# A change to a kernel

A Trainium2 kernel in raw Bass. Each change is traced through the code before it is run; then its result is given, and at the end why.

## The inputs

From the reference program:

~~~python
kernel_name = 'mk_cond_seq_d1_seqx_r4_96e6b1'
~~~

The reference program's inputs, by name, type and shape:

~~~text
x: float32 [8, 512, 256]
cond_1024: float32 [8, 256]
L0_cond_Wc: float32 [256, 1536]
L0_cond_bc: float32 [1536]
L0_cond_Wq: float32 [256, 256]
L0_cond_bq: float32 [256]
L0_cond_Wk: float32 [256, 256]
L0_cond_bk: float32 [256]
L0_cond_Wv: float32 [256, 256]
L0_cond_bv: float32 [256]
L0_cond_Wo: float32 [256, 256]
L0_cond_bo: float32 [256]
L0_cond_W1: float32 [256, 1024]
L0_cond_b1: float32 [1024]
L0_cond_W2: float32 [1024, 256]
L0_cond_b2: float32 [256]
~~~

## The kernel

This version passes the check below. Parts that the changes do not touch are left out, as marked.

~~~python
from contextlib import ExitStack
import concourse.bass as bass
from concourse import mybir
F32 = mybir.dt.float32
F32R = mybir.dt.float32r
BF16 = mybir.dt.bfloat16
ALU = mybir.AluOpType
ACT = mybir.ActivationFunctionType
AXX = mybir.AxisListType.X
NB, S, H = 8, 512, 256
NH, DH = 16, 16
MLP = 4 * H
P = 128
KC = H // P
TT = S // P
JT = MLP // P
NSLOT = 6
PART_AT = ((0, 1, 2), (2, 1, 0))
SLOT_RUNS = (((0, 0, 3), (3, 0, 2), (5, 0, 1)), ((0, 0, 3), (3, 1, 2), (5, 2, 1)))
MROW = NSLOT * DH
KROWS = MROW + 2
G = 4
NG = NH // G
STEPS = NG * TT
EPS = 1e-5
QK_BANKS = (4, 5, 2, 3)
C_BLOCKS = (1, 0) + (3,) * (STEPS - 4) + (4, 4)
TURN_BLOCKS, QK_BLOCKS, V_BLOCKS = (1, 1), (0, 1, 0, 1), (0, 1, 0, 1)
UP_BLOCKS, DOWN_BLOCKS = (1, 1, 1), (2, 2, 2, 2, 2, 0, 0, 0)
assert sum(map(sum, (C_BLOCKS, TURN_BLOCKS, QK_BLOCKS, V_BLOCKS, UP_BLOCKS, DOWN_BLOCKS))) == NH * TT
HALF, EXTRA = NH * TT // 2, 8
OLD_BLOCKS = (4,) * 6 + (0,) * (STEPS - 6)
NEW_BLOCKS = (0,) * 6 + (4,) * (STEPS - 6)
OLD_TURN = 5
assert HALF + EXTRA + sum(OLD_BLOCKS) == NH * TT and OLD_TURN < STEPS // 2
WO_AT, LN2_AT, TURN_AT = 2, 5, 5
HB, HR = 2, 3
SH1, SC1, G1, SH2, SC2, G2 = range(6)
def dit_block(nc, x, c, Wc, bc, Wq, bq, Wk, bk, Wv, bv, Wo, bo, W1, b1, W2, b2, out,
              c6_scr, parts_scr, y_scr, r_scr):
    with ExitStack() as ctx:
        def sb(name, shape, dt=F32):
            return ctx.enter_context(nc.sbuf_tensor(name, shape, dt))
        def sem(name):
            return ctx.enter_context(nc.semaphore(name))
        ps = ctx.enter_context(nc.psum_tensor("ps", [P, 8, 512], F32))
        wqkvo = [sb(f"wqkvo_{n}", [P, 4, KC, H], F32R) for n in ("hi", "lo")]
        w1 = [sb(f"w1_{n}", [P, KC, MLP], F32R) for n in ("hi", "lo")]
        w2 = [sb(f"w2_{n}", [P, JT, H], F32R) for n in ("hi", "lo")]
        bo_b = sb("bo_b", [P, H])
        b2_b = sb("b2_b", [P, H])
        bias_t = sb("bias_t", [P, 3 * KC + JT])
# ... lines 53 to 55 left out
        ident = sb("ident", [P, P])
        mhalf = sb("mhalf", [P, TT])
        warm = sb("warm", [P, 2])
        mod = sb("mod", [P, 12, NB])
        xa = sb("xa", [P, TT, H])
# ... lines 61 to 70 left out
        kst = [sb(f"kst{n}", [P, NH, S], BF16) for n in (0, 1)]
        stage = qst[1][:].rearrange("p h s -> p (h s)").bitcast(F32).rearrange("p (n f) -> p n f", n=2)
        mlp_stage = kst[1][:].rearrange("p h s -> p (h s)").bitcast(F32)
        vaug = [sb(f"vaug{n}", [P, TT, NH, 2 * DH]) for n in (0, 1)]
        wc_half = [vaug[0][:].rearrange("p t h d -> p (t h d)")[:, 0:6 * H],
                   qst[0][:].rearrange("p h s -> p (h s)").bitcast(F32)[:, 0:6 * H]]
# ... lines 77 to 82 left out
        yc = sb("yc", [P, KC, S])
# ... lines 84 to 94 left out
        hh = sb("hh", [P, HR, S], F32R)
        hl = sb("hl", [P, HR, S], F32R)
        osb = xn[1]
        c_loaded, wc_loaded, bc_loaded, bias_loaded = sem("c_loaded"), sem("wc_loaded"), sem("bc_loaded"), sem("bias_loaded")
        wqkvo_loaded, wmlp_loaded, w_split = sem("wqkvo_loaded"), sem("wmlp_loaded"), sem("w_split")
        c6_written, warm_set = sem("c6_written"), sem("warm_set")
        const_set, ident_set, prep_dve, prep_pe, prep_act = (
            sem("const_set"), sem("ident_set"), sem("prep_dve"), sem("prep_pe"), sem("prep_act"))
        xa_loaded = sem("xa_loaded")
        xd_loaded = sem("xd_loaded")
        ga_loaded = sem("ga_loaded")
# ... lines 106 to 118 left out
        parts_written = [sem(f"parts_written_{w}{m}") for w in "qk" for m in range(KC)]
# ... lines 120 to 156 left out
        def schedule(step, engine):
            for i in (-2, -1, 0, 1):
                step(i, i % 2)
            with engine.Fori(2, 5, 2) as i:
                step(i, 0)
                step(i + 1, 1)
            for i in (6, 7, 8):
                step(i, i % 2)
        def runs(i, lag):
            return not isinstance(i, int) or 0 <= i + lag < NB
        def later(i, lag, n):
            return not isinstance(i, int) or i + lag >= n
        def final(b):
            return isinstance(b, int) and b == NB - 1
        def z_of(n, b):
            return rb if n == 1 and final(b) else z[n]
        def zh_of(n, b):
            return zh[0] if final(b) else zh[n]
        def zl_of(n, b):
            return zl[0] if final(b) else zl[n]
        def xn_of(n, b):
            return xd if n == 1 and final(b) else xn[n]
        def x1_of(b):
            return xa if final(b) else x1
        def c_blocks(i, s):
            return (OLD_BLOCKS[s], NEW_BLOCKS[s]) if isinstance(i, int) and i == 0 else (0, C_BLOCKS[s])
        def tail_blocks(i):
            new = NEW_BLOCKS if isinstance(i, int) and i == 0 else C_BLOCKS
            return NH * TT - sum(map(sum, (new, TURN_BLOCKS, QK_BLOCKS, V_BLOCKS)))
        def early(i):
            return isinstance(i, int) and i < 0
        block = ctx.enter_context(nc.Block())
        @block.sync
        def _(sp):
            sp.dma_start(stage[0:NB, 1, 0:H], c).then_inc(c_loaded, 16)
            for k in range(KC):
                sp.dma_start(wc_half[k], Wc[k * P:(k + 1) * P, :]).then_inc(wc_loaded, 16)
            sp.dma_start(xa[:], x[0].rearrange("(t p) f -> p t f", p=P)).then_inc(xa_loaded, 16)
            sp.dma_start(stage[0:NB, 1, 256:256 + 6 * H], bc.rearrange("(o f) -> o f", o=1).broadcast_to([NB, 6 * H]))\
                .then_inc(bc_loaded, 16)
            for n, w in enumerate((Wq, Wk, Wv, Wo)):
                sp.dma_start(stage[:, 0, n * 512:(n + 1) * 512].rearrange("p (c f) -> p c f", c=KC),
                             w.rearrange("(c p) f -> p c f", p=P)).then_inc(wqkvo_loaded, 16)
            at = 0
            for b, rows in ((bq, KC), (bk, KC), (bv, KC), (b1, JT)):
                sp.dma_start(stage[at:at + rows, 1, 1792:1920], b.rearrange("(c p) -> c p", p=P)).then_inc(bias_loaded, 16)
                at += rows
            sp.dma_start(mlp_stage[:, 0:2048].rearrange("p (c f) -> p c f", c=KC), W1.rearrange("(c p) f -> p c f", p=P))\
                .then_inc(wmlp_loaded, 16)
            sp.dma_start(mlp_stage[:, 2048:4096].rearrange("p (c f) -> p c f", c=JT), W2.rearrange("(c p) f -> p c f", p=P))\
                .then_inc(wmlp_loaded, 16)
            for d, b in ((bo_b, bo), (b2_b, b2)):
                sp.dma_start(d[:], b.rearrange("(o f) -> o f", o=1).broadcast_to([P, H])).then_inc(wmlp_loaded, 16)
            sp.wait_ge(prep_dve, 4)
            sp.dma_start(c6_scr[:], stage[0:NB, 1, 256:256 + 6 * H]).then_inc(c6_written, 16)
            def step(i, par):
                if runs(i, 2) and later(i, 2, 1) and not early(i) or early(i) and not later(i, 2, 1):
                    b = i + 3 if early(i) else i + 2
                    sp.wait_ge(tp_done[0], b)
                    sp.dma_start(xa[:], x[bass.ds(b, 1)].rearrange("o (t p) f -> p (o t) f", p=P)).then_inc(xa_loaded, 16)
                if runs(i, 0):
                    if later(i, 0, 1):
# ... lines 219 to 225 left out
                def load_maxima(stack, first, last, loaded):
                    for n in range(2):
                        sp.dma_start(stack[MROW + n:MROW + n + 1, first:last, :], mrow[0:last - first, n, :]).then_inc(loaded, 16)
# ... lines 229 to 241 left out
                def write_parts(b, j):
                    sp.wait_ge(part_l, 4 * b + j + 1)
                    for slot, part, n in SLOT_RUNS[j // 2]:
                        sp.dma_start(parts_scr[j, slot:slot + n].rearrange("n p s -> p n s"), parts[:, j, part:part + n, :])\
                            .then_inc(parts_written[j], 16)
                def load_stack(b, w, m):
                    stk = (qst, kst)[w][par]
                    sp.wait_ge(parts_written[2 * w + m], 48 * b + 48)
                    sp.dma_start(stk[0:MROW, 8 * m:8 * m + 8, :], parts_scr[2 * w + m].rearrange("n (d h) s -> (n d) h s", d=DH))\
                        .then_inc(stack_loaded[m], 16)
# ... lines 252 to 263 left out
                if runs(i, 0):
                    sp.wait_ge(r_written, 16 * i + 16)
                    for k in range(KC):
                        sp.dma_start(rb[:, k, :], r_scr[8 * k:8 * k + 8].unsqueeze(1).broadcast_to([8, DH, S])).then_inc(rb_loaded, 16)
                if runs(i, 2):
                    if early(i) and later(i, 2, 1):
                        sp.wait_ge(c6_written, 16)
                        sp.wait_ge(prep_pe, 4)
                        sp.wait_ge(w_split, 2)
                    load_stack(i + 2, 0, 0)
                    load_stack(i + 2, 0, 1)
                    if early(i) and later(i, 2, 1):
                        sp.wait_ge(const_set, 6)
                    load_stack(i + 2, 1, 0)
                    load_stack(i + 2, 1, 1)
                if early(i) and runs(i, 1):
# ... lines 280 to 290 left out
        def _(pool):
            pool.memset(ident[:], 0.0).then_inc(ident_set, 1)
            pool.wait_ge(ident_set, 1)
            pool.affine_select(out=ident[:], in_=ident[:], compare_op=ALU.not_equal, fill=1.0, base=0,
                               pattern=[[-1, P]], channel_multiplier=1).then_inc(ident_set, 1)
            pool.memset(warm[:], 0.0).then_inc(warm_set, 1)
            pool.memset(mhalf[:], -0.5).then_inc(const_set, 1)
            pool.wait_ge(const_set, 1)
            pool.memset(kst[0][MROW:KROWS, :, :], -1.0).then_inc(const_set, 1)
            pool.wait_ge(const_set, 2)
            pool.memset(vaug[1][:, :, :, DH:], 1.0).then_inc(const_set, 1)
            pool.wait_ge(const_set, 3)
            def mlp_weights():
                pool.wait_ge(w_split, 4)
                pool.tensor_tensor(w1[1][:].rearrange("p c f -> p (c f)"), mlp_stage[:, 0:2048],
                                   w1[0][:].rearrange("p c f -> p (c f)").bitcast(F32), ALU.subtract).then_inc(const_set, 1)
                pool.tensor_tensor(w2[1][:].rearrange("p c f -> p (c f)"), mlp_stage[:, 2048:4096],
                                   w2[0][:].rearrange("p c f -> p (c f)").bitcast(F32), ALU.subtract).then_inc(const_set, 1)
                pool.wait_ge(const_set, 6)
                pool.memset(kst[1][MROW:KROWS, :, :], -1.0).then_inc(const_set, 1)
            def norm(n, b):
                pool.wait_ge(stat_done[n], 3 * b + 3)
                pool.tensor_tensor(rstd[n][:], vare[n][:], mhalf[:], ALU.pow).then_inc(rstd_done[n], 1)
            def z_lo(n, b):
                pool.wait_ge(zh_done[n], 2 * b + 2)
                pool.tensor_tensor(zl[n][:], z[n][:], zh[n][:].bitcast(F32), ALU.subtract).then_inc(zl_done[n], 1)
            def step(i, par):
                if runs(i, -1) and not final(i - 1):
                    norm(1, i - 1)
                if runs(i, 2) and later(i, 2, 2):
                    norm(0, i + 2)
                if early(i) and not later(i, 2, 1):
                    norm(0, 0)
                    pool.wait_ge(prep_pe, 2)
                    pool.memset(vaug[0][:, :, :, DH:], 1.0).then_inc(const_set, 1)
                    norm(0, 1)
                def add_b2():
                    pool.wait_ge(gm_loaded, 16 * i)
                    pool.wait_ge(yh_done, i)
                    pool.wait_ge(yl_done, i)
                    pool.tensor_tensor(gbias, gm[:], b2_b[:], ALU.mult).then_inc(gb2_done, 1)
                    pool.wait_ge(gb2_done, i)
                    pool.wait_ge(xn_done[1], i)
                    pool.tensor_tensor(x1_of(i - 1)[:], x1_of(i - 1)[:], gbias.unsqueeze(1).broadcast_to([P, TT, H]),
                                       ALU.add).then_inc(x1g_done, 1)
                if runs(i, -1) and not final(i - 1):
                    add_b2()
                if runs(i, 0):
                    pool.wait_ge(ga_loaded, 16 * i + 16)
                    if later(i, 0, 1):
                        pool.wait_ge(x1g_done, i)
                    pool.tensor_tensor(gbias, ga[:], bo_b[:], ALU.mult).then_inc(gbo_done, 1)
                    pool.wait_ge(gbo_done, i + 1)
                    pool.wait_ge(xd_loaded, 16 * i + 16)
                    pool.tensor_tensor(xd[:], xd[:], gbias.unsqueeze(1).broadcast_to([P, TT, H]), ALU.add).then_inc(xg_done, 1)
                if runs(i, 2):
                    b = i + 2
                    for j in range(4):
                        if j == 2 and runs(i, -1):
                            z_lo(1, i - 1)
                        pool.wait_ge(part_m, 4 * b + j + 1)
                        pool.tensor_tensor(parts[:, j, PART_AT[j // 2][2], :], rest[:, j % 2, :], parts[:, j, 1, :], ALU.subtract).then_inc(part_l, 1)
                    if early(i) and later(i, 2, 1):
                        mlp_weights()
                if runs(i, -1):
                    b = i - 1
                    for j in range(JT):
                        pool.wait_ge(hh_done, JT * b + j + 1)
                        pool.tensor_tensor(hl[:, j % HR, :], hb[:, j % HB, :], hh[:, j % HR, :].bitcast(F32), ALU.subtract).then_inc(hl_done, 1)
                        if final(i) and j == LN2_AT:
                            norm(1, i)
                        if final(b) and j == JT // 2:
                            add_b2()
            schedule(step, pool)
        @block.scalar
        def _(act):
            act.wait_ge(warm_set, 1)
            act.wait_ge(prep_pe, 1)
            act.activation(z[0][:, 0, 0:KC * NB], ps[:, 0, 0:KC * NB], ACT.Exp, scale=-1.0).then_inc(prep_act, 1)
            def load_table(func):
                act.activation(warm[:, 1:2], warm[:, 0:1], func)
            def modulate(n, b, banks, shift, scale):
                act.wait_ge(tp_done[n], b + 1)
                if n == 1 and later(b, 3, 3) and (not isinstance(b, int) or b + 3 < NB):
                    act.wait_ge(zl_done[0], b + 4)
                if n == 0 and later(b, -4, 0):
                    act.wait_ge(hl_done, JT * (b - 3))
                if n == 1 and final(b):
                    act.wait_ge(yn_done, NB)
                elif n == 1 and later(b, -1, 0):
                    act.wait_ge(hl_done, JT * b)
                if n == 0 and later(b, 0, 1):
                    act.wait_ge(zl_done[0], b)
                for k in range(KC):
                    act.activation(z_of(n, b)[:, k, :], ps[:, banks + k, :], ACT.Identity, bias=mod[:, 2 * shift + k, bass.ds(b, 1)],
                                   scale=mod[:, 2 * scale + k, bass.ds(b, 1)]).then_inc(z_done[n], 1)
            def evacuate_y(b, g):
                act.wait_ge(pv_done, STEPS * b + TT * g + TT)
                if g >= 2:
                    act.wait_ge(y_written[g % 2], 32 * b + 16)
                elif later(b, 0, 1):
                    act.wait_ge(yn_done, b)
                act.activation(ysb[:, g % 2, :], ps[:, 4 + g % 2, :], ACT.Copy).then_inc(y_evac, 1)
            def step(i, par):
                if runs(i, 0):
                    for j in range(4):
                        act.wait_ge(parts_written[j], 48 * (i + 2) if runs(i, 1) else 48 * NB)
                    for s in range(STEPS):
                        for p in range(2):
                            act.wait_ge(st_done, 32 * i + 2 * s + p + 1)
                            if s >= 2:
                                act.wait_ge(pv_done, STEPS * i + s - 1)
                            elif later(i, 0, 1):
                                act.wait_ge(pv_done, STEPS * i)
                            act.activation(prob[:, s % 2, 2 * p:2 * p + 2, :], ps[:, 2 * p:2 * p + 2, :], ACT.Exp,
                                           scale=1.0 / DH).then_inc(exp_done, 1)
                        if s >= 5 and s % TT == 1:
                            evacuate_y(i, s // TT - 1)
                if runs(i, 2):
                    if not later(i, 2, 1):
                        act.wait_ge(prep_dve, 7)
                    modulate(0, i + 2, 2, SH1, SC1)
                if runs(i, 0):
                    evacuate_y(i, NG - 1)
                if runs(i, -1) and not final(i - 1):
                    modulate(1, i - 1, 0, SH2, SC2)
                if runs(i, 2):
                    b = i + 2
                    for j in range(4):
                        act.wait_ge(qk_done, 4 * b + j + 1)
                        if later(i, 2, 1) and not runs(i, 0):
                            act.wait_ge(parts_written[j], 48 * b)
                        act.activation(parts[:, j, PART_AT[j // 2][0], :], ps[:, QK_BANKS[j], :], ACT.Identity,
                                       bias=bqk[:, j // 2, j % 2:j % 2 + 1]).then_inc(part_h, 1)
                    for n in range(2):
                        act.wait_ge(v_done, 2 * b + n + 1)
                        act.activation(vaug[par][:, 2 * n:2 * n + 2, :, 0:DH],
                                       ps[:, 4 + n, :].rearrange("p (t h d) -> p t h d", t=2, d=DH), ACT.Copy).then_inc(vaug_done, 1)
                if early(i) and not later(i, 2, 1):
                    act.wait_ge(wmlp_loaded, 64)
                    act.activation(w1[0][:].rearrange("p c f -> p (c f)"), mlp_stage[:, 0:2048], ACT.Copy).then_inc(w_split, 1)
                    act.activation(w2[0][:].rearrange("p c f -> p (c f)"), mlp_stage[:, 2048:4096], ACT.Copy).then_inc(w_split, 1)
                if runs(i, -1):
                    b = i - 1
                    if not final(b):
                        load_table(ACT.Gelu)
                    for j in range(JT):
                        act.wait_ge(w1_done, JT * b + j + 1)
                        if j >= HB or final(b):
                            act.wait_ge(hl_done, JT * b + j - HB + 1)
                        else:
                            act.wait_ge(zl_done[1], i)
                        act.activation(hb[:, j % HB, :], ps[:, 4 + j % 2, :], ACT.Gelu, bias=b1_t[:, j:j + 1]).then_inc(gelu_done, 1)
                    if runs(i, 1):
                        load_table(ACT.Exp)
                    if final(i):
                        modulate(1, i, 6, SH2, SC2)
            schedule(step, act)
        @block.tensor
        def _(pe):
            def three(out_, ah, al, bh, bl, start, stop=True):
                for n, (a, b) in enumerate(((ah, bh), (ah, bl), (al, bh))):
                    m = pe.matmul(out_, a, b, start=start and n == 0, stop=stop and n == 2, skip_group_check=True)
                return m
            pe.wait_ge(ident_set, 2)
            pe.wait_ge(c_loaded, 16)
            for k in range(KC):
                m = pe.transpose(ps[:, 0, k * NB:(k + 1) * NB], stage[0:NB, 1, k * P:(k + 1) * P], ident[0:NB, 0:NB])
            m.then_inc(prep_pe, 1)
            pe.wait_ge(prep_dve, 3)
            pe.wait_ge(wc_loaded, 16 * KC)
            for n in range(3):
                for k in range(KC):
                    m = pe.matmul(ps[0:NB, 1 + n, :], z[0][:, 1, k * NB:(k + 1) * NB], wc_half[k][:, n * 512:(n + 1) * 512],
                                  start=k == 0, stop=k == KC - 1)
            m.then_inc(prep_pe, 1)
            pe.wait_ge(prep_dve, 4)
            for n in range(12):
                m = pe.transpose(ps[:, 4, n * NB:(n + 1) * NB], stage[0:NB, 1, 256 + n * P:256 + (n + 1) * P], ident[0:NB, 0:NB])
            m.then_inc(prep_pe, 1)
            pe.wait_ge(bias_loaded, 64)
            nb = 3 * KC + JT
            pe.transpose(ps[:, 5, 0:nb], stage[0:nb, 1, 1792:1920], ident[0:nb, 0:nb]).then_inc(prep_pe, 1)
            def transposes(n, b, bank):
                pe.wait_ge(xn_done[n], b + 1)
                for k in range(KC):
                    for t in range(TT):
                        m = pe.transpose(ps[:, bank + k, t * P:(t + 1) * P], xn_of(n, b)[:, t, k * P:(k + 1) * P], ident[:])
                m.then_inc(tp_done[n], 1)
            block_at = [0]
            def scores(i, par, blocks, banks=(6, 7)):
                for _ in range(blocks if runs(i, 1) else 0):
                    n = block_at[0]
                    block_at[0] = (n + 1) % (NH * TT)
                    h, t = n // TT, n % TT
                    if n >= len(banks):
                        pe.wait_ge(max_done, 64 * (i + 1) + n - len(banks) + 1)
                    if t == 0 and h % 8 == 0:
                        pe.wait_ge(stack_loaded[h // 8], 32 * (i + 2))
                    if n == 0:
                        if later(i, 1, 1):
                            pe.wait_ge(mrow_done, 2 * (i + 1))
                    pe.matmul(ps[:, banks[n % len(banks)], :], qst[1 - par][0:MROW, h, t * P:(t + 1) * P], kst[1 - par][0:MROW, h, :],
                              start=True, stop=True).then_inc(s_done, 1)
# ... lines 495 to 514 left out
            def transposed_scores(b, par, s, p):
                g, kt = s // TT, s % TT
                for q in (2 * p, 2 * p + 1):
                    m = pe.matmul(ps[:, q, :], kst[par][0:KROWS, G * g + q, kt * P:(kt + 1) * P],
                                  qst[par][0:KROWS, G * g + q, :], start=True, stop=True)
                m.then_inc(st_done, 1)
            def first_transposed(b, par):
                if later(b, 0, 1):
                    pe.wait_ge(m_loaded, 32 * (b + 1))
                else:
                    pe.wait_ge(half_loaded, 32)
                pe.wait_ge(part_l, 4 * (b + 2) if runs(b, 1) else 4 * NB)
                if later(b, 0, 2):
                    pe.wait_ge(o_gated, b - 1)
                for p in range(2):
                    transposed_scores(b, par, 0, p)
            def step(i, par):
                has_b, has_c, has_a, has_mlp = runs(i, 1), runs(i, 0), runs(i, 2), runs(i, -1)
                others = (lambda n: 0) if early(i) else (lambda n: n)
                if has_c:
                    if not later(i, 0, 1):
                        pe.wait_ge(const_set, 7)
                        first_transposed(i, par)
                    pe.wait_ge(vaug_done, 2 * (i + 2) if has_b else 2 * NB)
                    for s in range(STEPS):
                        old, new = c_blocks(i, s)
                        def between(first, last):
                            scores(i - 1, 1 - par, min(last, old) - first)
                            scores(i, par, min(last, old + new) - max(first, old))
# ... lines 544 to 569 left out
                if has_a:
                    b = i + 2
                    if not later(i, 2, 1):
                        pe.wait_ge(w_split, 2)
                        pe.wait_ge(prep_dve, 7)
                    for w in range(2):
                        for m in range(2):
                            if w == 0 and has_c:
# ... lines 578 to 585 left out
                        for m in range(2):
                            for k in range(KC):
                                last = pe.matmul(ps[:, QK_BANKS[2 * w + m], :], wqkvo[0][:, w, k, m * P:(m + 1) * P], zl[0][:, k, :],
                                                 start=False, stop=k == KC - 1)
                            last.then_inc(qk_done, 1)
                            scores(i, par, others(QK_BLOCKS[2 * w + m]))
                    for t in range(TT):
                        if t % 2 == 0:
                            pe.wait_ge(rest_done, 4 * b + t // 2 + 1)
                        for k in range(KC):
# ... lines 596 to 598 left out
                        if t % 2:
                            m.then_inc(v_done, 1)
                        scores(i, par, others(V_BLOCKS[t]))
                else:
                    scores(i, par, others(sum(QK_BLOCKS + V_BLOCKS)))
                def wo_products(bank):
                    pe.wait_ge(yh_done, i + 1)
                    for t in range(TT):
                        f = slice(t * P, (t + 1) * P)
                        for k in range(KC):
                            for n in range(2):
                                pe.matmul(ps[:, bank + t // 2, (t % 2) * H:(t % 2 + 1) * H], yh[:, k, f], wqkvo[n][:, 3, k, :],
                                          start=k == 0 and n == 0 and t % 2 == 0, stop=False, skip_group_check=True)
                    if not final(i):
                        first_transposed(i + 1, 1 - par)
                    pe.wait_ge(yl_done, i + 1)
                    for t in range(TT):
                        f = slice(t * P, (t + 1) * P)
                        for k in range(KC):
                            m = pe.matmul(ps[:, bank + t // 2, (t % 2) * H:(t % 2 + 1) * H], yl[:, k, f], wqkvo[0][:, 3, k, :],
                                          start=False, stop=k == KC - 1, skip_group_check=True)
                        if t % 2:
                            m.then_inc(wo_done, 1)
# ... lines 622 to 683 left out
            schedule(step, pe)
        @block.vector
        def _(dve):
            dve.wait_ge(prep_act, 1)
            e = z[0][:, 0, 0:KC * NB]
            dve.tensor_scalar(e, e, 1.0, None, ALU.add).then_inc(prep_dve, 1)
            dve.wait_ge(prep_dve, 1)
            dve.reciprocal(z[0][:, 0, 64:64 + KC * NB], e).then_inc(prep_dve, 1)
            dve.wait_ge(prep_dve, 2)
            dve.tensor_tensor(z[0][:, 1, 0:KC * NB], ps[:, 0, 0:KC * NB], z[0][:, 0, 64:64 + KC * NB], ALU.mult).then_inc(prep_dve, 1)
            def statistics(n, b, src, t):
                if t == 0:
                    if later(b, 0, 1):
                        dve.wait_ge(xn_done[n], b)
                    if n == 1:
                        dve.wait_ge(x1_done, b + 1)
                    else:
                        dve.wait_ge(xa_loaded, 16 * (b + 1))
                m = dve.bn_stats(stats[n][:, t, :], src[:, t, :])
                if t == TT - 1:
                    m.then_inc(stat_done[n], 1)
            def variance(n, b):
                dve.wait_ge(stat_done[n], 3 * b + 1)
                dve.memset(vare[n][:], EPS)
                for t in range(TT):
                    m = dve.bn_aggr(mv[n][:, t, :], stats[n][:, t, :])
                m.then_inc(stat_done[n], 1)
                dve.wait_ge(stat_done[n], 3 * b + 2)
                dve.tensor_tensor(vare[n][:], mv[n][:, :, 1], vare[n][:], ALU.add).then_inc(stat_done[n], 1)
            def normalise(n, b, src, t):
                if t == 0:
                    dve.wait_ge(rstd_done[n], b + 1)
                    if n == 1 and later(b, 0, 1) and not final(b):
                        dve.wait_ge(out_written, 16 * b)
                    dve.wait_ge(stat_done[n], 3 * b + 3)
                m = dve.tensor_scalar(xn_of(n, b)[:, t, :], src[:, t, :], mv[n][:, t, 0:1], rstd[n][:, t:t + 1],
                                      ALU.subtract, ALU.mult)
                if t == TT - 1:
                    m.then_inc(xn_done[n], 1)
# ... lines 723 to 726 left out
                    variance(n, b)
                elif k > TT:
                    normalise(n, b, src, k - TT - 1)
            for t in range(TT):
                statistics(0, 0, xa, t)
            variance(0, 0)
            dve.wait_ge(prep_pe, 2)
            dve.wait_ge(bc_loaded, 16)
            c6 = stage[0:NB, 1, 256:256 + 6 * H]
            dve.tensor_tensor(c6, ps[0:NB, 1:4, :].rearrange("p n f -> p (n f)"), c6, ALU.add).then_inc(prep_dve, 1)
            for t in range(TT):
                normalise(0, 0, xa, t)
            dve.wait_ge(prep_pe, 3)
            dve.tensor_copy(mod[:].rearrange("p n b -> p (n b)"), ps[:, 4, 0:12 * NB]).then_inc(prep_dve, 1)
            dve.wait_ge(prep_dve, 5)
            for n in (SC1, SC2):
                m = dve.tensor_scalar(mod[:, 2 * n:2 * n + 2, :], mod[:, 2 * n:2 * n + 2, :], 1.0, None, ALU.add)
            m.then_inc(prep_dve, 1)
            dve.wait_ge(wqkvo_loaded, 64)
            dve.tensor_copy(wqkvo[0][:].rearrange("p n c f -> p (n c f)"), stage[:, 0, :]).then_inc(w_split, 1)
            dve.wait_ge(w_split, 1)
            dve.tensor_tensor(wqkvo[1][:].rearrange("p n c f -> p (n c f)"), stage[:, 0, :],
                              wqkvo[0][:].rearrange("p n c f -> p (n c f)").bitcast(F32), ALU.subtract).then_inc(w_split, 1)
            dve.wait_ge(prep_pe, 4)
            dve.tensor_copy(bias_t[:], ps[:, 5, 0:3 * KC + JT]).then_inc(prep_dve, 1)
            dve.wait_ge(prep_dve, 7)
            block_at = [0]
            def row_max(i, blocks, banks=(6, 7)):
                if not runs(i, 1):
                    return
                for _ in range(blocks):
                    n = block_at[0]
                    block_at[0] = (n + 1) % (NH * TT)
                    if n == 0 and later(i, 1, 1):
                        dve.wait_ge(mt_done, i + 1)
                    dve.wait_ge(s_done, 64 * (i + 1) + n + 1)
                    h, t = n // TT, n % TT
                    dve.tensor_reduce(mx[:, t, h:h + 1], ps[:, banks[n % len(banks)], :], AXX, ALU.max).then_inc(max_done, 1)
            def z_hi(n, b):
                for k in range(KC):
                    dve.wait_ge(z_done[n], 2 * b + k + 1)
                    dve.tensor_copy(zh_of(n, b)[:, k, :], z_of(n, b)[:, k, :]).then_inc(zh_done[n], 1)
            def z_lo(n, b):
                dve.wait_ge(zh_done[n], 2 * (b + 1))
                dve.tensor_tensor(zl_of(n, b)[:], z_of(n, b)[:], zh_of(n, b)[:].bitcast(F32), ALU.subtract).then_inc(zl_done[n], 1)
# ... lines 772 to 785 left out
            def step(i, par):
# ... lines 787 to 811 left out
                    for t in range(TT):
                        statistics(0, 1, xa, t)
                    variance(0, 1)
                row_max(i, others(TURN_BLOCKS[1]))
                if has_mlp and not final(i - 1):
                    z_hi(1, i - 1)
                    if not has_a:
# ... lines 819 to 829 left out
                for j in range(4):
# ... lines 831 to 834 left out
                    if j == 3 and has_c:
                        dve.wait_ge(den_loaded, 16 * (i + 1))
                        dve.reciprocal(rec, den).then_inc(rec_done, 1)
                    if j < 3:
                        row_max(i, others(QK_BLOCKS[j]))
                row_max(i, others(sum(V_BLOCKS[2:4])))
                if has_a and not later(i, 2, 1):
                    for t in range(TT):
                        normalise(0, 1, xa, t)
                def y_norm(part):
                    if part == 0:
                        dve.wait_ge(yc_loaded, 32 * (i + 1))
                        dve.wait_ge(rb_loaded, 32 * (i + 1))
                        dve.tensor_tensor(yc[:], yc[:], rb[:], ALU.mult).then_inc(yn_done, 1)
                    if part == 1:
                        dve.wait_ge(v_done, 2 * (i + 3) if has_a else 2 * NB)
                        dve.wait_ge(yn_done, i + 1)
                        for k in range(KC):
                            m = dve.tensor_scalar(yh[:, k, :], yc[:, k, :], bv_t[:, k:k + 1], None, ALU.add)
                        m.then_inc(yh_done, 1)
                    if part == 2:
                        dve.wait_ge(yh_done, i + 1)
                        for k in range(KC):
                            m = dve.scalar_tensor_tensor(out=yl[:, k, :], in0=yc[:, k, :], scalar=bv_t[:, k:k + 1],
                                                         in1=yh[:, k, :].bitcast(F32), op0=ALU.add, op1=ALU.subtract)
                        m.then_inc(yl_done, 1)
# ... lines 861 to 920 left out
_INS = ["x", "cond_1024"] + ["L0_cond_" + n for n in ("Wc", "bc", "Wq", "bq", "Wk", "bk", "Wv", "bv", "Wo", "bo", "W1", "b1", "W2", "b2")]
QK_FEATURES = tuple("L0_cond_" + n for n in ("Wq", "bq", "Wk", "bk"))
def kernel(**inputs):
# ... lines 924 to 929 left out
    for name in _INS:
# ... lines 931 to 935 left out
        args.append(nc.dram_tensor(f"in_{name}_dram", a.shape, _mybir.dt.from_np(a.dtype), kind="ExternalInput").ap())
    args.append(nc.dram_tensor("out_0_dram", (NB, S, H), _mybir.dt.float32, kind="ExternalOutput").ap())
    args.append(nc.dram_tensor("c6_scratch", (NB, 6 * H), _mybir.dt.float32).ap())
    args.append(nc.dram_tensor("parts_scratch", (2 * KC, NSLOT, P, S), _mybir.dt.bfloat16).ap())
    args.append(nc.dram_tensor("y_scratch", (NH, 2 * DH, S), _mybir.dt.float32).ap())
    args.append(nc.dram_tensor("r_scratch", (NH, S), _mybir.dt.float32).ap())
# ... lines 942 to 945 left out
~~~

## The check

Each version is built for the chip and then run in the instruction-level simulator with its race detector on. The run must end, and the outputs must be finite and agree with the reference within bounds. A version can fail by a data race, a semaphore race, a deadlock, NaN or inf, wrong values, a read of memory that it has not written, or a refusal by the build. The simulator fills memory that was never written with NaN and refuses most reads of bytes that still belong to an earlier tile.

## Change 1, to the kernel above

~~~diff
--- before.py
+++ after.py
@@ -24,6 +24,7 @@
 STEPS = NG * TT
 EPS = 1e-5
 QK_BANKS = (4, 5, 2, 3)
+MOD_BANKS = (1, 6, 7)
 C_BLOCKS = (1, 0) + (3,) * (STEPS - 4) + (4, 4)
 TURN_BLOCKS, QK_BLOCKS, V_BLOCKS = (1, 1), (0, 1, 0, 1), (0, 1, 0, 1)
 UP_BLOCKS, DOWN_BLOCKS = (1, 1, 1), (2, 2, 2, 2, 2, 0, 0, 0)
@@ -95,11 +96,15 @@
         hh = sb("hh", [P, HR, S], F32R)
         hl = sb("hl", [P, HR, S], F32R)
         osb = xn[1]
-        c_loaded, wc_loaded, bc_loaded, bias_loaded = sem("c_loaded"), sem("wc_loaded"), sem("bc_loaded"), sem("bias_loaded")
-        wqkvo_loaded, wmlp_loaded, w_split = sem("wqkvo_loaded"), sem("wmlp_loaded"), sem("w_split")
+        c_loaded, bc_loaded, bias_loaded = sem("c_loaded"), sem("bc_loaded"), sem("bias_loaded")
+        wc_loaded = [sem("wc_loaded_first"), sem("wc_loaded_rest")]
+        wqkvo_loaded, wmlp_loaded = [sem(f"wqkvo_loaded_{n}") for n in ("qk", "vo")], sem("wmlp_loaded")
+        w_split, mlp_split = sem("w_split"), sem("mlp_split")
         c6_written, warm_set = sem("c6_written"), sem("warm_set")
-        const_set, ident_set, prep_dve, prep_pe, prep_act = (
-            sem("const_set"), sem("ident_set"), sem("prep_dve"), sem("prep_pe"), sem("prep_act"))
+        const_set, ident_set, krows_set = sem("const_set"), sem("ident_set"), sem("krows_set")
+        c_turned, c_exp, silu_done = sem("c_turned"), sem("c_exp"), sem("silu_done")
+        c6_done, c6_added, mod_turned, mod_set = sem("c6_done"), sem("c6_added"), sem("mod_turned"), sem("mod_set")
+        bias_turned, bias_set = sem("bias_turned"), sem("bias_set")
         xa_loaded = sem("xa_loaded")
         xd_loaded = sem("xd_loaded")
         ga_loaded = sem("ga_loaded")
@@ -189,26 +194,33 @@
         @block.sync
         def _(sp):
             sp.dma_start(stage[0:NB, 1, 0:H], c).then_inc(c_loaded, 16)
+            sp.dma_start(xa[:], x[0].rearrange("(t p) f -> p t f", p=P)).then_inc(xa_loaded, 16)
             for k in range(KC):
-                sp.dma_start(wc_half[k], Wc[k * P:(k + 1) * P, :]).then_inc(wc_loaded, 16)
-            sp.dma_start(xa[:], x[0].rearrange("(t p) f -> p t f", p=P)).then_inc(xa_loaded, 16)
+                sp.dma_start(wc_half[k][:, 0:2 * H], Wc[k * P:(k + 1) * P, 0:2 * H]).then_inc(wc_loaded[0], 16)
             sp.dma_start(stage[0:NB, 1, 256:256 + 6 * H], bc.rearrange("(o f) -> o f", o=1).broadcast_to([NB, 6 * H]))\
                 .then_inc(bc_loaded, 16)
-            for n, w in enumerate((Wq, Wk, Wv, Wo)):
+            def qkvo_weights(n, w, loaded):
                 sp.dma_start(stage[:, 0, n * 512:(n + 1) * 512].rearrange("p (c f) -> p c f", c=KC),
-                             w.rearrange("(c p) f -> p c f", p=P)).then_inc(wqkvo_loaded, 16)
+                             w.rearrange("(c p) f -> p c f", p=P)).then_inc(loaded, 16)
+            qkvo_weights(0, Wq, wqkvo_loaded[0])
+            qkvo_weights(1, Wk, wqkvo_loaded[0])
             at = 0
             for b, rows in ((bq, KC), (bk, KC), (bv, KC), (b1, JT)):
                 sp.dma_start(stage[at:at + rows, 1, 1792:1920], b.rearrange("(c p) -> c p", p=P)).then_inc(bias_loaded, 16)
                 at += rows
+            for k in range(KC):
+                sp.dma_start(wc_half[k][:, 2 * H:], Wc[k * P:(k + 1) * P, 2 * H:]).then_inc(wc_loaded[1], 16)
+            qkvo_weights(2, Wv, wqkvo_loaded[1])
+            qkvo_weights(3, Wo, wqkvo_loaded[1])
             sp.dma_start(mlp_stage[:, 0:2048].rearrange("p (c f) -> p c f", c=KC), W1.rearrange("(c p) f -> p c f", p=P))\
                 .then_inc(wmlp_loaded, 16)
             sp.dma_start(mlp_stage[:, 2048:4096].rearrange("p (c f) -> p c f", c=JT), W2.rearrange("(c p) f -> p c f", p=P))\
                 .then_inc(wmlp_loaded, 16)
             for d, b in ((bo_b, bo), (b2_b, b2)):
                 sp.dma_start(d[:], b.rearrange("(o f) -> o f", o=1).broadcast_to([P, H])).then_inc(wmlp_loaded, 16)
-            sp.wait_ge(prep_dve, 4)
-            sp.dma_start(c6_scr[:], stage[0:NB, 1, 256:256 + 6 * H]).then_inc(c6_written, 16)
+            def modulation_rows():
+                sp.wait_ge(c6_added, 2)
+                sp.dma_start(c6_scr[:], stage[0:NB, 1, 256:256 + 6 * H]).then_inc(c6_written, 16)
             def step(i, par):
                 if runs(i, 2) and later(i, 2, 1) and not early(i) or early(i) and not later(i, 2, 1):
                     b = i + 3 if early(i) else i + 2
@@ -268,12 +280,16 @@
                 if runs(i, 2):
                     if early(i) and later(i, 2, 1):
                         sp.wait_ge(c6_written, 16)
-                        sp.wait_ge(prep_pe, 4)
-                        sp.wait_ge(w_split, 2)
+                        sp.wait_ge(mod_turned, 2)
+                        sp.wait_ge(bias_turned, 1)
+                        sp.wait_ge(w_split, 4)
+                    if early(i) and not later(i, 2, 1):
+                        modulation_rows()
+                        sp.wait_ge(c6_done, 2)
                     load_stack(i + 2, 0, 0)
                     load_stack(i + 2, 0, 1)
                     if early(i) and later(i, 2, 1):
-                        sp.wait_ge(const_set, 6)
+                        sp.wait_ge(const_set, 5)
                     load_stack(i + 2, 1, 0)
                     load_stack(i + 2, 1, 1)
                 if early(i) and runs(i, 1):
@@ -296,17 +312,15 @@
             pool.memset(warm[:], 0.0).then_inc(warm_set, 1)
             pool.memset(mhalf[:], -0.5).then_inc(const_set, 1)
             pool.wait_ge(const_set, 1)
-            pool.memset(kst[0][MROW:KROWS, :, :], -1.0).then_inc(const_set, 1)
+            pool.memset(vaug[1][:, :, :, DH:], 1.0).then_inc(const_set, 1)
             pool.wait_ge(const_set, 2)
-            pool.memset(vaug[1][:, :, :, DH:], 1.0).then_inc(const_set, 1)
-            pool.wait_ge(const_set, 3)
             def mlp_weights():
-                pool.wait_ge(w_split, 4)
+                pool.wait_ge(mlp_split, 2)
                 pool.tensor_tensor(w1[1][:].rearrange("p c f -> p (c f)"), mlp_stage[:, 0:2048],
                                    w1[0][:].rearrange("p c f -> p (c f)").bitcast(F32), ALU.subtract).then_inc(const_set, 1)
                 pool.tensor_tensor(w2[1][:].rearrange("p c f -> p (c f)"), mlp_stage[:, 2048:4096],
                                    w2[0][:].rearrange("p c f -> p (c f)").bitcast(F32), ALU.subtract).then_inc(const_set, 1)
-                pool.wait_ge(const_set, 6)
+                pool.wait_ge(const_set, 5)
                 pool.memset(kst[1][MROW:KROWS, :, :], -1.0).then_inc(const_set, 1)
             def norm(n, b):
                 pool.wait_ge(stat_done[n], 3 * b + 3)
@@ -321,8 +335,6 @@
                     norm(0, i + 2)
                 if early(i) and not later(i, 2, 1):
                     norm(0, 0)
-                    pool.wait_ge(prep_pe, 2)
-                    pool.memset(vaug[0][:, :, :, DH:], 1.0).then_inc(const_set, 1)
                     norm(0, 1)
                 def add_b2():
                     pool.wait_ge(gm_loaded, 16 * i)
@@ -352,6 +364,9 @@
                         pool.tensor_tensor(parts[:, j, PART_AT[j // 2][2], :], rest[:, j % 2, :], parts[:, j, 1, :], ALU.subtract).then_inc(part_l, 1)
                     if early(i) and later(i, 2, 1):
                         mlp_weights()
+                    elif early(i):
+                        pool.wait_ge(c6_done, 2)
+                        pool.memset(vaug[0][:, :, :, DH:], 1.0).then_inc(const_set, 1)
                 if runs(i, -1):
                     b = i - 1
                     for j in range(JT):
@@ -365,8 +380,11 @@
         @block.scalar
         def _(act):
             act.wait_ge(warm_set, 1)
-            act.wait_ge(prep_pe, 1)
-            act.activation(z[0][:, 0, 0:KC * NB], ps[:, 0, 0:KC * NB], ACT.Exp, scale=-1.0).then_inc(prep_act, 1)
+            act.wait_ge(c_turned, 1)
+            act.activation(z[0][:, 0, 0:KC * NB], ps[:, 0, 0:KC * NB], ACT.Exp, scale=-1.0).then_inc(c_exp, 1)
+            act.wait_ge(const_set, 1)
+            act.activation(kst[0][MROW:KROWS, :, :], mhalf[MROW:KROWS, 0:1].unsqueeze(2).broadcast_to([KROWS - MROW, NH, S]), ACT.Copy,
+                           scale=2.0).then_inc(krows_set, 1)
             def load_table(func):
                 act.activation(warm[:, 1:2], warm[:, 0:1], func)
             def modulate(n, b, banks, shift, scale):
@@ -408,7 +426,7 @@
                             evacuate_y(i, s // TT - 1)
                 if runs(i, 2):
                     if not later(i, 2, 1):
-                        act.wait_ge(prep_dve, 7)
+                        act.wait_ge(mod_set, 2)
                     modulate(0, i + 2, 2, SH1, SC1)
                 if runs(i, 0):
                     evacuate_y(i, NG - 1)
@@ -418,6 +436,8 @@
                     b = i + 2
                     for j in range(4):
                         act.wait_ge(qk_done, 4 * b + j + 1)
+                        if j == 0 and not later(i, 2, 1):
+                            act.wait_ge(bias_set, 1)
                         if later(i, 2, 1) and not runs(i, 0):
                             act.wait_ge(parts_written[j], 48 * b)
                         act.activation(parts[:, j, PART_AT[j // 2][0], :], ps[:, QK_BANKS[j], :], ACT.Identity,
@@ -428,8 +448,8 @@
                                        ps[:, 4 + n, :].rearrange("p (t h d) -> p t h d", t=2, d=DH), ACT.Copy).then_inc(vaug_done, 1)
                 if early(i) and not later(i, 2, 1):
                     act.wait_ge(wmlp_loaded, 64)
-                    act.activation(w1[0][:].rearrange("p c f -> p (c f)"), mlp_stage[:, 0:2048], ACT.Copy).then_inc(w_split, 1)
-                    act.activation(w2[0][:].rearrange("p c f -> p (c f)"), mlp_stage[:, 2048:4096], ACT.Copy).then_inc(w_split, 1)
+                    act.activation(w1[0][:].rearrange("p c f -> p (c f)"), mlp_stage[:, 0:2048], ACT.Copy).then_inc(mlp_split, 1)
+                    act.activation(w2[0][:].rearrange("p c f -> p (c f)"), mlp_stage[:, 2048:4096], ACT.Copy).then_inc(mlp_split, 1)
                 if runs(i, -1):
                     b = i - 1
                     if not final(b):
@@ -456,21 +476,25 @@
             pe.wait_ge(c_loaded, 16)
             for k in range(KC):
                 m = pe.transpose(ps[:, 0, k * NB:(k + 1) * NB], stage[0:NB, 1, k * P:(k + 1) * P], ident[0:NB, 0:NB])
-            m.then_inc(prep_pe, 1)
-            pe.wait_ge(prep_dve, 3)
-            pe.wait_ge(wc_loaded, 16 * KC)
-            for n in range(3):
-                for k in range(KC):
-                    m = pe.matmul(ps[0:NB, 1 + n, :], z[0][:, 1, k * NB:(k + 1) * NB], wc_half[k][:, n * 512:(n + 1) * 512],
-                                  start=k == 0, stop=k == KC - 1)
-            m.then_inc(prep_pe, 1)
-            pe.wait_ge(prep_dve, 4)
-            for n in range(12):
-                m = pe.transpose(ps[:, 4, n * NB:(n + 1) * NB], stage[0:NB, 1, 256 + n * P:256 + (n + 1) * P], ident[0:NB, 0:NB])
-            m.then_inc(prep_pe, 1)
+            m.then_inc(c_turned, 1)
+            def modulation(chunks):
+                pe.wait_ge(wc_loaded[min(chunks[0], 1)], 16 * KC)
+                for n in chunks:
+                    for k in range(KC):
+                        m = pe.matmul(ps[0:NB, MOD_BANKS[n], :], yc[:, 1, k * NB:(k + 1) * NB],
+                                      wc_half[k][:, n * 512:(n + 1) * 512], start=k == 0, stop=k == KC - 1)
+                m.then_inc(c6_done, 1)
+            def turn_modulation(turn, first, last):
+                pe.wait_ge(c6_added, turn)
+                for n in range(first, last):
+                    m = pe.transpose(ps[:, 0, 64 + n * NB:64 + (n + 1) * NB], stage[0:NB, 1, 256 + n * P:256 + (n + 1) * P], ident[0:NB, 0:NB])
+                m.then_inc(mod_turned, 1)
+            pe.wait_ge(silu_done, 3)
+            modulation((0,))
+            turn_modulation(1, 0, 4)
             pe.wait_ge(bias_loaded, 64)
             nb = 3 * KC + JT
-            pe.transpose(ps[:, 5, 0:nb], stage[0:nb, 1, 1792:1920], ident[0:nb, 0:nb]).then_inc(prep_pe, 1)
+            pe.transpose(ps[:, 1, 0:nb], stage[0:nb, 1, 1792:1920], ident[0:nb, 0:nb]).then_inc(bias_turned, 1)
             def transposes(n, b, bank):
                 pe.wait_ge(xn_done[n], b + 1)
                 for k in range(KC):
@@ -533,7 +557,8 @@
                 others = (lambda n: 0) if early(i) else (lambda n: n)
                 if has_c:
                     if not later(i, 0, 1):
-                        pe.wait_ge(const_set, 7)
+                        pe.wait_ge(const_set, 6)
+                        pe.wait_ge(krows_set, 1)
                         first_transposed(i, par)
                     pe.wait_ge(vaug_done, 2 * (i + 2) if has_b else 2 * NB)
                     for s in range(STEPS):
@@ -571,7 +596,6 @@
                     b = i + 2
                     if not later(i, 2, 1):
                         pe.wait_ge(w_split, 2)
-                        pe.wait_ge(prep_dve, 7)
                     for w in range(2):
                         for m in range(2):
                             if w == 0 and has_c:
@@ -589,6 +613,9 @@
                                                  start=False, stop=k == KC - 1)
                             last.then_inc(qk_done, 1)
                             scores(i, par, others(QK_BLOCKS[2 * w + m]))
+                    if not later(i, 2, 1):
+                        modulation((1, 2))
+                        pe.wait_ge(w_split, 4)
                     for t in range(TT):
                         if t % 2 == 0:
                             pe.wait_ge(rest_done, 4 * b + t // 2 + 1)
@@ -599,6 +626,8 @@
                         if t % 2:
                             m.then_inc(v_done, 1)
                         scores(i, par, others(V_BLOCKS[t]))
+                    if not later(i, 2, 1):
+                        turn_modulation(2, 4, 12)
                 else:
                     scores(i, par, others(sum(QK_BLOCKS + V_BLOCKS)))
                 def wo_products(bank):
@@ -684,13 +713,13 @@
             schedule(step, pe)
         @block.vector
         def _(dve):
-            dve.wait_ge(prep_act, 1)
+            dve.wait_ge(c_exp, 1)
             e = z[0][:, 0, 0:KC * NB]
-            dve.tensor_scalar(e, e, 1.0, None, ALU.add).then_inc(prep_dve, 1)
-            dve.wait_ge(prep_dve, 1)
-            dve.reciprocal(z[0][:, 0, 64:64 + KC * NB], e).then_inc(prep_dve, 1)
-            dve.wait_ge(prep_dve, 2)
-            dve.tensor_tensor(z[0][:, 1, 0:KC * NB], ps[:, 0, 0:KC * NB], z[0][:, 0, 64:64 + KC * NB], ALU.mult).then_inc(prep_dve, 1)
+            dve.tensor_scalar(e, e, 1.0, None, ALU.add).then_inc(silu_done, 1)
+            dve.wait_ge(silu_done, 1)
+            dve.reciprocal(z[0][:, 0, 64:64 + KC * NB], e).then_inc(silu_done, 1)
+            dve.wait_ge(silu_done, 2)
+            dve.tensor_tensor(yc[:, 1, 0:KC * NB], ps[:, 0, 0:KC * NB], z[0][:, 0, 64:64 + KC * NB], ALU.mult).then_inc(silu_done, 1)
             def statistics(n, b, src, t):
                 if t == 0:
                     if later(b, 0, 1):
@@ -727,29 +756,35 @@
                     variance(n, b)
                 elif k > TT:
                     normalise(n, b, src, k - TT - 1)
+            def add_c6(turn, first, banks):
+                c6 = stage[0:NB, 1, 256 + first:256 + first + 512 * len(banks)]
+                dve.wait_ge(c6_done, turn)
+                dve.wait_ge(bc_loaded, 16)
+                dve.tensor_tensor(c6, ps[0:NB, banks[0]:banks[-1] + 1, :].rearrange("p n f -> p (n f)"), c6, ALU.add).then_inc(c6_added, 1)
+            def set_modulation(turn, first, last, scale):
+                dve.wait_ge(mod_turned, turn)
+                dve.tensor_copy(mod[:, first:last, :].rearrange("p n b -> p (n b)"), ps[:, 0, 64 + first * NB:64 + last * NB]).then_inc(mod_set, 1)
+                dve.wait_ge(mod_set, 2 * turn - 1)
+                dve.tensor_scalar(mod[:, 2 * scale:2 * scale + 2, :], mod[:, 2 * scale:2 * scale + 2, :], 1.0, None, ALU.add).then_inc(mod_set, 1)
+            def split_weights(turn):
+                w = slice(2 * turn, 2 * turn + 2)
+                src = stage[:, 0, 1024 * turn:1024 * turn + 1024]
+                dve.wait_ge(wqkvo_loaded[turn], 32)
+                dve.tensor_copy(wqkvo[0][:, w].rearrange("p n c f -> p (n c f)"), src).then_inc(w_split, 1)
+                dve.wait_ge(w_split, 2 * turn + 1)
+                dve.tensor_tensor(wqkvo[1][:, w].rearrange("p n c f -> p (n c f)"), src,
+                                  wqkvo[0][:, w].rearrange("p n c f -> p (n c f)").bitcast(F32), ALU.subtract).then_inc(w_split, 1)
             for t in range(TT):
                 statistics(0, 0, xa, t)
             variance(0, 0)
-            dve.wait_ge(prep_pe, 2)
-            dve.wait_ge(bc_loaded, 16)
-            c6 = stage[0:NB, 1, 256:256 + 6 * H]
-            dve.tensor_tensor(c6, ps[0:NB, 1:4, :].rearrange("p n f -> p (n f)"), c6, ALU.add).then_inc(prep_dve, 1)
+            add_c6(1, 0, (1,))
             for t in range(TT):
                 normalise(0, 0, xa, t)
-            dve.wait_ge(prep_pe, 3)
-            dve.tensor_copy(mod[:].rearrange("p n b -> p (n b)"), ps[:, 4, 0:12 * NB]).then_inc(prep_dve, 1)
-            dve.wait_ge(prep_dve, 5)
-            for n in (SC1, SC2):
-                m = dve.tensor_scalar(mod[:, 2 * n:2 * n + 2, :], mod[:, 2 * n:2 * n + 2, :], 1.0, None, ALU.add)
-            m.then_inc(prep_dve, 1)
-            dve.wait_ge(wqkvo_loaded, 64)
-            dve.tensor_copy(wqkvo[0][:].rearrange("p n c f -> p (n c f)"), stage[:, 0, :]).then_inc(w_split, 1)
-            dve.wait_ge(w_split, 1)
-            dve.tensor_tensor(wqkvo[1][:].rearrange("p n c f -> p (n c f)"), stage[:, 0, :],
-                              wqkvo[0][:].rearrange("p n c f -> p (n c f)").bitcast(F32), ALU.subtract).then_inc(w_split, 1)
-            dve.wait_ge(prep_pe, 4)
-            dve.tensor_copy(bias_t[:], ps[:, 5, 0:3 * KC + JT]).then_inc(prep_dve, 1)
-            dve.wait_ge(prep_dve, 7)
+            set_modulation(1, 0, 4, SC1)
+            split_weights(0)
+            dve.wait_ge(bias_turned, 1)
+            dve.tensor_copy(bias_t[:], ps[:, 1, 0:3 * KC + JT]).then_inc(bias_set, 1)
+            dve.wait_ge(bias_set, 1)
             block_at = [0]
             def row_max(i, blocks, banks=(6, 7)):
                 if not runs(i, 1):
@@ -812,6 +847,7 @@
                     for t in range(TT):
                         statistics(0, 1, xa, t)
                     variance(0, 1)
+                    split_weights(1)
                 row_max(i, others(TURN_BLOCKS[1]))
                 if has_mlp and not final(i - 1):
                     z_hi(1, i - 1)
@@ -839,8 +875,10 @@
                         row_max(i, others(QK_BLOCKS[j]))
                 row_max(i, others(sum(V_BLOCKS[2:4])))
                 if has_a and not later(i, 2, 1):
+                    add_c6(2, 512, (6, 7))
                     for t in range(TT):
                         normalise(0, 1, xa, t)
+                    set_modulation(2, 4, 12, SC2)
                 def y_norm(part):
                     if part == 0:
                         dve.wait_ge(yc_loaded, 32 * (i + 1))
~~~

### Trace

1. Hunks in diff order.
- `MOD_BANKS = (1, 6, 7)` is new.
- Semaphores: `prep_*` are split into `c_turned`, `c_exp`, `silu_done`, `c6_done`, `c6_added`, `mod_turned`, `mod_set`, `bias_turned` and `bias_set`. `wc_loaded` and `wqkvo_loaded` become pairs. `mlp_split` and `krows_set` are added.
- SP: `xa` loads earlier; Wc loads as columns 0:512, then 512:1536; Wq/Wk load before Wv/Wo; the `c6_scr` write moves into step -2; the stack waits change.
- Pool: the kst[0] row memset goes; the vaug[0] memset moves behind `c6_done` 2; const_set counts fall by one.
- ACT: Exp signals `c_exp`; an ACTIVATE fills kst[0] rows 96:98; `mod_set`, `bias_set` and `mlp_split` are used.
- PE: modulation chunk 0 goes to bank 1, chunks 1 and 2 to banks 6 and 7 in step -2; modulation transposes use bank 0 from column 64, the bias transpose bank 1.
- DVE: SiLU output goes to `yc[:, 1, 0:16]`; c6 add, modulation copy and weight split each run in two turns.

2. Column arithmetic. Chunk 0 covers 0:512, which is SH1 and SC1, four 128-wide pieces. `turn_modulation(1, 0, 4)` writes bank 0 columns 64:96, and `set_modulation(1, 0, 4, SC1)` reads 64:96, then adds 1 to `mod[:, 2:4]`. Turn 2 writes 96:160 and reads 96:160 into `mod[:, 4:12]`; SC2=4 gives 8:10. `add_c6(2, 512, (6, 7))` covers stage columns 768:1792, width 1024, equal to two banks. Bias rows start at 1792. All twelve pieces are covered once.

3. Is Wc complete when read? `modulation((0,))` waits `wc_loaded[0]` at 32, two DMAs of 16. `modulation((1, 2))` has min(1,1)=1 and waits `wc_loaded[1]` at 32. The Trainium skill's DMA page says only the full increment means the data landed, and both waits ask for the full total. The stationary operand `yc[:, 1, ...]` is written before `silu_done` 3, which PE waits for. The next printed writer of `yc` is the y path of batch 0, after step -2. Any alias of `yc` is left out.

4. Can a later user overwrite wc_half? wc_half[0] is vaug[0] and wc_half[1] is qst[0].
- Pool memsets vaug[0] only after `pool.wait_ge(c6_done, 2)`.
- ACT writes `vaug[0][..., 0:DH]` after `v_done` 1. That comes from a V matmul issued after `modulation((1, 2))`, and the skill's TensorE page says matmuls complete in program order.
- SP calls `load_stack(0, 0, 0)` after `sp.wait_ge(c6_done, 2)`.

These three overwriters are held.

5. stage is qst[1]. Its overwriting load, step -1, waits `c6_written` 16, `mod_turned` 2, `bias_turned` 1 and `w_split` 4. These cover the DRAM write, both modulation transposes, the bias transpose, and the reads by both splits. The c tile at 0:256 is read before `c_turned`, which precedes all of it.

6. const_set: mhalf gives 1, vaug[1] gives 2, vaug[0] in step -2 gives 3, the two MLP subtractions in step -1 give 4 and 5, and kst[1] rows give 6. SP waits 5 before overwriting mlp_stage rows 0:96; Pool's memset touches partitions 96:98. PE waits 6 and `krows_set` 1. The ACT wait at 1 can be met only by the mhalf memset, since the second is behind `pool.wait_ge(const_set, 1)`. `mlp_split` reaches 2 from ACT and Pool waits 2. The counts agree.

7. Is the new ACTIVATE legal? `mhalf[96:98, 0:1]` is [2,1]; unsqueezed and broadcast it is [2,16,512], like the output. Input and output start at partition 96. -0.5 times 2.0 is -1, exact in BF16. The kst[0] stack load writes rows 0:96 only, so it never overlaps.

8. PSUM bank 0: ACT Exp reads it, then DVE multiplies it; PE writes again only after `silu_done` 3 and `c6_added` 1. Turn 2 waits `c6_added` 2, which on DVE follows `set_modulation(1)`. Bank 1: `add_c6(1)` reads it, and the bias transpose is behind `c6_added` 1. These same-bank pairs are ordered.

9. Banks 6 and 7: does a score of batch 0 overtake `add_c6(2)`? `others` is zero for early steps and `runs(-2, 1)` is false. PE ends its step -2 A phase with `turn_modulation(2, 4, 12)`, which waits `c6_added` 2. Later PE writes to 6 and 7 follow that wait.

10. Bank 0 after turn 2: DVE's copy in `set_modulation(2)` has no direct answering wait on PE. In step -1 the projections need zh of batch 1, which DVE produces after that copy in its queue. Whether an early score pass uses bank 0 before them is in left-out step lines. The printed default is banks 6 and 7, and `first_transposed` comes at step 0, after those projections. No conflict shows in print.

11. Removed `prep_dve` 7 waits. ACT's first modulate reads `mod[:, 0:4]` behind `mod_set` 2, the scale add. Its `modulate(1, 0)` reads 6:10 after `tp_done[1]`, which rests on a DVE normalise queued after `mod_set` 4. `bqk` is behind `bias_set` 1 at j == 0. On PE, QK weights are behind `w_split` 2 and V weights behind 4. `split_weights(1)` waits 3 before its subtract, and `w` slices 2:4 match stage 1024:2048.

12. Does step -2 cycle? PE's wait for `w_split` 4 needs DVE's split, after statistics of batch 1. Those need the second xa load, which needs only `tp_done[0]` 1. PE had issued those transposes earlier. PE's V products then need `rest_done`, fed by ACT and DVE from finished QK. DVE's `add_c6(2)` needs `c6_done` 2, signalled before the V products. PE turn 2 needs `c6_added` 2; DVE then needs `mod_turned` 2. SP waits for `c6_added` 2 after the xa load is issued. Pool's norm for batch 1 needs only the DVE statistics. The chain has no back edge among printed lines.

13. Weighing. No certain fault was found. The riskiest new access is the late Wc read from vaug[0] and qst[0]; `sp.wait_ge(c6_done, 2)`, `pool.wait_ge(c6_done, 2)` and the PE order before `v_done` close it. What remains is a hidden alias of `yc` or an unprinted early use of bank 0. The forecast is a pass.

Verdict before the run: it passes the check (chance of passing: 85 in 100).

### Result

The version passed the check. It also gave the right result on a Trainium2 chip.

## Why change 1 passed

A near version failed with a data race:

~~~text
PsumBankConflict: PSUM bank conflict (core 0): DVE READ(ps) and the earlier PE WRITE(ps) both use PSUM bank 0, partitions 0-31, and nothing orders them: the earlier instruction is PE instruction #9 and engine DVE is only synchronized with PE instructions through #8.
Prior Instruction I-2260 :  PE Matmult wait:S[bias_loaded]>=64 out=[dt.float32@ps_set+256:[[4096, 128], [1, 14]]] in=[dt.float32@ident_set:[[128, 14], [1, 14]], dt.float32@qst1_set+3840:[[4096, 14], [1, 128]]] start_tensor_calc=True stop_tensor_calc=True is_transpose=True tile_size=(32, 128) tile_position=(0, 0)  update:S[bias_turned]++1
[cut]
~~~

From that version to this one:

~~~diff
--- before.py
+++ after.py
@@ -482,5 +482,5 @@
                 for n in chunks:
                     for k in range(KC):
-                        m = pe.matmul(ps[0:NB, MOD_BANKS[n], :], z[0][:, 1, 384 + k * NB:384 + (k + 1) * NB],
+                        m = pe.matmul(ps[0:NB, MOD_BANKS[n], :], yc[:, 1, k * NB:(k + 1) * NB],
                                       wc_half[k][:, n * 512:(n + 1) * 512], start=k == 0, stop=k == KC - 1)
                 m.then_inc(c6_done, 1)
@@ -495,5 +495,5 @@
             pe.wait_ge(bias_loaded, 64)
             nb = 3 * KC + JT
-            pe.transpose(ps[:, 0, 256:256 + nb], stage[0:nb, 1, 1792:1920], ident[0:nb, 0:nb]).then_inc(bias_turned, 1)
+            pe.transpose(ps[:, 1, 0:nb], stage[0:nb, 1, 1792:1920], ident[0:nb, 0:nb]).then_inc(bias_turned, 1)
             def transposes(n, b, bank):
                 pe.wait_ge(xn_done[n], b + 1)
@@ -720,5 +720,5 @@
             dve.reciprocal(z[0][:, 0, 64:64 + KC * NB], e).then_inc(silu_done, 1)
             dve.wait_ge(silu_done, 2)
-            dve.tensor_tensor(z[0][:, 1, 384:384 + KC * NB], ps[:, 0, 0:KC * NB], z[0][:, 0, 64:64 + KC * NB], ALU.mult).then_inc(silu_done, 1)
+            dve.tensor_tensor(yc[:, 1, 0:KC * NB], ps[:, 0, 0:KC * NB], z[0][:, 0, 64:64 + KC * NB], ALU.mult).then_inc(silu_done, 1)
             def statistics(n, b, src, t):
                 if t == 0:
@@ -784,5 +784,5 @@
             split_weights(0)
             dve.wait_ge(bias_turned, 1)
-            dve.tensor_copy(bias_t[:], ps[:, 0, 256:256 + 3 * KC + JT]).then_inc(bias_set, 1)
+            dve.tensor_copy(bias_t[:], ps[:, 1, 0:3 * KC + JT]).then_inc(bias_set, 1)
             dve.wait_ge(bias_set, 1)
             block_at = [0]
~~~

The easiest place to break is the bias transpose, which follows `turn_modulation(1, 0, 4)` on PE with only `pe.wait_ge(bias_loaded, 64)` between. `mod_turned` 1 releases DVE to read bank 0, columns 64:96, in `set_modulation(1, 0, 4, SC1)`, and no PE wait between that increment and the bias transpose answers that read.

The near version put the bias transpose at `ps[:, 0, 256:256 + nb]`. The message names that write, I-2260, PE #9, and a DVE read of bank 0 synchronized only through #8; that read is likely the `set_modulation` copy. Disjoint columns do not help: the message and the Trainium skill's PSUM page both go by bank and partitions.

Here the transpose writes `ps[:, 1, 0:nb]`. The earlier DVE user of bank 1 is `add_c6(1, 0, (1,))`. Its increment of `c6_added` is awaited inside `turn_modulation` before the transpose, and DVE reads the bias only after `bias_turned` 1.

The same edit moved the SiLU result out of `z[0][:, 1, 384:400]`. The ACT call `modulate(0, 0, 2, SH1, SC1)` fills that slice before the late `modulation((1, 2))` would read it, so that was likely a second fault (not run). `yc[:, 1, 0:16]` has no printed writer in that interval.

The trace in hindsight. The forecast was right. Step 8 decided it: bank 1's DVE read ends before `c6_added` 1, and the bias transpose stands behind that wait. Step 3 covers the `yc` operand. Step 13 ranked the late Wc read as riskiest, while the near run points to the bank of the bias transpose, which step 8 had closed. Step 3 left open an alias of `yc`, and step 10 rested on left-out lines for bank 0 after turn 2; step 12 did so for the feeder of `rest_done`. The simulator pass found no fault from any of them, and the chip run gave the right result, though one right run does not prove every order.

To carry over. When setup work is split so that PE continues while DVE reads an earlier result, check each new PE write by PSUM bank and partitions, not columns, for a wait on that read. Check also that an operand kept for the late part is not in a buffer refilled in between.
